# A change to a kernel

A Trainium2 kernel in Tile for eight cores. Each change is traced through the code before it is run; then its result is given, and at the end why.

## The inputs

From the reference program:

~~~python
kernel_name = 'mk_vit_tower_d1_tok_img768_r4_a7be16'
~~~

The reference program's inputs, by name, type and shape, before any split over the cores:

~~~text
x: bfloat16 [64, 3, 224, 224]
L0_tok_ln1_g: bfloat16 [768]
L0_tok_ln1_b: bfloat16 [768]
L0_tok_W: bfloat16 [768, 192]
L0_tok_b: bfloat16 [192]
L0_tok_ln2_g: bfloat16 [192]
L0_tok_ln2_b: bfloat16 [192]
L0_attn_w_qkv: bfloat16 [576, 192]
L0_attn_b_qkv: bfloat16 [576]
L0_attn_w_proj: bfloat16 [192, 192]
L0_attn_b_proj: bfloat16 [192]
L0_ffn_ln1_g: bfloat16 [192]
L0_ffn_ln1_b: bfloat16 [192]
L0_ffn_in_w: bfloat16 [576, 192]
L0_ffn_in_b: bfloat16 [576]
L0_ffn_out_w: bfloat16 [192, 192]
L0_ffn_out_b: bfloat16 [192]
L0_ffn_mlp_w1: bfloat16 [192, 768]
L0_ffn_mlp_b1: bfloat16 [768]
L0_ffn_mlp_w2: bfloat16 [768, 192]
L0_ffn_mlp_b2: bfloat16 [192]
L0_ffn_ln2_g: bfloat16 [192]
L0_ffn_ln2_b: bfloat16 [192]
L0_ffn_gate_w: bfloat16 [4, 192]
L0_ffn_gate_b: bfloat16 [4]
L0_ffn_exp_w1: bfloat16 [4, 192, 768]
L0_ffn_exp_b1: bfloat16 [4, 768]
L0_ffn_exp_w2: bfloat16 [4, 768, 192]
L0_ffn_exp_b2: bfloat16 [4, 192]
~~~

## The kernel

This version passes the check below.

~~~python
from itertools import chain
from concourse import mybir
from concourse.masks import make_identity
F32 = mybir.dt.float32
BF = mybir.dt.bfloat16
ALU = mybir.AluOpType
ACTF = mybir.ActivationFunctionType
NG = 2
NT = 7
P = 112
D = 192
GC = NT * P
EPS = 1e-5
CHUNKS = ((0, 4), (4, 3))
def input_shard_spec():
    return {"x": (("core_a", "core_b", "hbm"), None, None, None)}
class Kern:
    def __init__(self, tc, ins, outs):
        self.tc, self.nc, self.ins, self.out = tc, tc.nc, ins, outs[0]
    def tile(self, shape, dt, name):
        return self.const.tile(shape, dt, name=name)
    def padded(self, shape, name, ones=False, eng=None):
        t = self.tile(shape, BF, name)
        flat = t[96:128].rearrange("p a b c -> p (a b c)" if len(shape) == 4 else "p a b -> p (a b)" if len(shape) == 3 else "p a b c d -> p (a b c d)")
        (eng or self.nc.vector).memset(flat.bitcast(F32), 0.0)
        if ones:
            flat = t[96:97, 1].rearrange("p a b -> p (a b)") if len(shape) == 4 else t[96:97, 1]
            (eng or self.nc.vector).memset(flat.bitcast(mybir.dt.uint32), 0x3F803F80)
        return t
    def mm(self, shape, dt, name):
        return self.pmm.tile(shape, dt, name=name, tag="mm")
    def load_x(self, g, X):
        for b in range(4):
            for wh in range(2):
                for c in range(3):
                    src = self.ins["x"][4 * g + b, c, :, wh * P:wh * P + P].rearrange("(h q) w -> h q w", q=16)
                    lo = 56 * wh + 14 * b
                    eng = self.nc.sync if g else (self.nc.sync, self.nc.scalar, self.nc.gpsimd)[c]
                    eng.dma_start(out=X[lo:lo + 14, g, c], in_=src)
    def row_bcast(self, name, n=P):
        t = self.tile([n, D], BF, name=f"bc_{name}")
        self.nc.gpsimd.dma_start(out=t[:], in_=self.ins[name][None, :].to_broadcast([n, D]))
        return t
    def setup_a(self):
        nc, ins = self.nc, self.ins
        self.wtg = self.hp.tile([128, 2, 6, D], BF, name="wtg", tag="hT")
        wt = self.wtg[:, 0]
        nc.scalar.dma_start(out=wt.rearrange("r (ph c) e -> r ph c e", ph=2),
                            in_=ins["L0_tok_W"][:, :].rearrange("(ph r c) e -> r ph c e", ph=2, c=3))
        self.g1 = self.tile([128, 6], BF, "g1")
        self.b1 = self.tile([128, 6], BF, "b1")
        for t, n in ((self.g1, "L0_tok_ln1_g"), (self.b1, "L0_tok_ln1_b")):
            nc.scalar.dma_start(out=t[:].rearrange("r (ph c) -> r ph c", ph=2),
                                in_=ins[n][:].rearrange("(ph r c) -> r ph c", ph=2, c=3))
        self.ident = self.tile([128, 128], BF, "ident")
        make_identity(nc, self.ident[:])
        self.ones = self.tile([128, 128], BF, "ones")
        nc.vector.memset(self.ones[:], 1.0)
        self.mhalf = self.tile([P, NT], F32, "mhalf")
        nc.vector.memset(self.mhalf[:], -0.5)
        self.eps = self.tile([P, 1], F32, "eps")
        nc.vector.memset(self.eps[:], EPS)
        junk = self.tile([P, 1], F32, "junk")
        nc.scalar.activation(out=junk[:], in_=self.eps[:], func=ACTF.Sqrt)
    def setup(self):
        nc, ins = self.nc, self.ins
        wt, wg, g1, b1 = self.wtg[:, 0], self.wtg[:, 1], self.g1, self.b1
        nc.vector.tensor_tensor(out=wg, in0=wt, in1=g1[:].unsqueeze(2).to_broadcast([128, 6, D]), op=ALU.mult)
        b1bc = self.work.tile([128, 6, P], BF, name="b1bc", tag="xk")
        nc.vector.tensor_copy(out=b1bc[:], in_=b1[:].unsqueeze(2).to_broadcast([128, 6, P]))
        ps = self.mm([128, 2, D], F32, "ps_c")
        for i in range(6):
            nc.tensor.matmul(ps[:, 0, :], lhsT=self.ones[:], rhs=wg[:, i, :], start=i == 0, stop=i == 5)
        for i in range(6):
            nc.tensor.matmul(ps[:P, 1, :], lhsT=b1bc[:, i, :], rhs=wt[:, i, :], start=i == 0, stop=i == 5)
        cs = self.tmp.tile([128, D], F32, name="cs")
        nc.scalar.mul(cs[:], ps[:, 0, :], 1.0 / 768)
        self.wc = self.tile([128, 6, D + 1], BF, "wc")
        nc.vector.tensor_tensor(out=self.wc[:, :, 0:D], in0=wg, in1=cs[:].unsqueeze(1).to_broadcast([128, 6, D]), op=ALU.subtract)
        nc.vector.memset(self.wc[:, :, D:D + 1], 1.0)
        tb = self.row_bcast("L0_tok_b")
        self.cbc = self.tile([P, D], F32, "cbc")
        nc.vector.tensor_tensor(out=self.cbc[:], in0=ps[:P, 1, :], in1=tb[:], op=ALU.add)
        self.g2 = self.row_bcast("L0_tok_ln2_g")
        self.b2 = self.row_bcast("L0_tok_ln2_b")
        self.turn = 0
        self.wqk = [self.padded([128, 2, 2, 12, 16], f"wqk{l}") for l in range(2)]
        self.wv = [self.padded([128, 2, 12, 16], f"wv{l}") for l in range(2)]
        self.wpt = [self.padded([128, 2, D], f"wpt{l}") for l in range(2)]
        self.xTs = [self.padded([128, 2, GC], f"xT{i}", True, None if i < 2 else nc.gpsimd) for i in range(3)]
        self.ks = [self.padded([128, 2, GC], f"k{i}", eng=nc.gpsimd if i == 0 else None) for i in range(2)]
        self.qm = [self.xp.tile([128, 2, 6, GC], BF, name="qm0", tag="X")]
        nc.gpsimd.memset(self.qm[0][:].rearrange("p a b c -> p (a b c)").bitcast(F32), 0.0)
        self.aTs = [self.padded([128, 2, NT * 2, 56], f"aT{i}", True, nc.gpsimd) for i in range(2)]
        self.gw = self.padded([128, 2, 4], "gw", eng=nc.gpsimd)
        self.w1 = self.padded([128, 2, 5, 768], "w1", eng=nc.gpsimd)
        self.tri = self.tile([P, NT, 4, 4], F32, "tri")
        nc.gpsimd.memset(self.tri[:], 0.0)
        for e in range(1, 4):
            nc.gpsimd.memset(self.tri[:, :, e, 0:e], 1.0)
    def setup_attn(self, l):
        nc, ins = self.nc, self.ins
        wq, bq, wp, bp = (("L0_attn_w_qkv", "L0_attn_b_qkv", "L0_attn_w_proj", "L0_attn_b_proj") if l == 1 else
                          ("L0_ffn_in_w", "L0_ffn_in_b", "L0_ffn_out_w", "L0_ffn_out_b"))
        stage = self.pp.tile([97, 2112], BF, name=f"stage{l}", tag="pt")
        nat = stage[:96, 0:1152].rearrange("r (a k) -> r a k", a=6)
        natp = stage[:96, 1152:1536].rearrange("r (a k) -> r a k", a=2)
        bt = stage[96:97, 1536:2112]
        nc.scalar.dma_start(out=nat, in_=ins[wq][:, :].rearrange("(a r) k -> r a k", r=96))
        nc.scalar.dma_start(out=natp, in_=ins[wp][:, :].rearrange("(a r) k -> r a k", r=96))
        nc.gpsimd.dma_start(out=bt, in_=ins[bq][None, :])
        wqk, wv, wpt = self.wqk[l - 1], self.wv[l - 1], self.wpt[l - 1]
        order = "k (d h) -> k h d" if l == 1 else "k (h d) -> k h d"
        for kk in range(2):
            ps = self.mm([96, 576], BF, "ps_w")
            for a in range(6):
                nc.tensor.transpose(ps[:, a * 96:(a + 1) * 96], nat[:, a, kk * 96:(kk + 1) * 96], self.ident[:96, :96])
            for s in range(3):
                src = ps[:, s * D:(s + 1) * D].rearrange(order, h=12)
                dst = wv[:96, kk] if s == 2 else wqk[:96, kk, s]
                nc.vector.tensor_copy(out=dst, in_=src)
        for s in range(3):
            src = bt[:, s * D:(s + 1) * D].rearrange(order, h=12)
            dst = wv[96:97, 1] if s == 2 else wqk[96:97, 1, s]
            nc.vector.tensor_copy(out=dst, in_=src)
        ps = self.mm([96, 2, D], BF, "ps_wp")
        for kk in range(2):
            for o in range(2):
                nc.tensor.transpose(ps[:, kk, o * 96:(o + 1) * 96], natp[:, o, kk * 96:(kk + 1) * 96], self.ident[:96, :96])
        nc.vector.tensor_copy(out=wpt[:96], in_=ps[:])
        nc.gpsimd.dma_start(out=wpt[96:97, 1, :], in_=ins[bp][None, :])
        return wqk, wv, wpt
    def setup_ffn(self):
        nc, ins = self.nc, self.ins
        w1 = self.w1
        w2 = self.tile([128, 5, 6, D], BF, "w2")
        for kk in range(2):
            nc.sync.dma_start(out=w1[:96, kk, 4, :], in_=ins["L0_ffn_mlp_w1"][kk * 96:(kk + 1) * 96, :])
            nc.sync.dma_start(out=w1[:96, kk, 0:4, :], in_=ins["L0_ffn_exp_w1"][:, kk * 96:(kk + 1) * 96, :].rearrange("e k h -> k e h"))
        nc.gpsimd.dma_start(out=w1[96:97, 1, 4, :], in_=ins["L0_ffn_mlp_b1"][None, :])
        nc.gpsimd.dma_start(out=w1[96:97, 1, 0:4, :], in_=ins["L0_ffn_exp_b1"][:, :][None, :, :])
        nc.sync.dma_start(out=w2[:, 4], in_=ins["L0_ffn_mlp_w2"][:, :].rearrange("(m r) e -> r m e", r=128))
        for e in range(4):
            nc.sync.dma_start(out=w2[:, e], in_=ins["L0_ffn_exp_w2"][e].rearrange("(m r) e -> r m e", r=128))
        self.w2 = w2
        gn = self.tile([4, D], BF, "gn")
        nc.gpsimd.dma_start(out=gn[:], in_=ins["L0_ffn_gate_w"][:, :])
        ps = self.mm([96, 2, 4], BF, "ps_g")
        for kk in range(2):
            nc.tensor.transpose(ps[:, kk, :], gn[:, kk * 96:(kk + 1) * 96], self.ident[:4, :4])
        nc.vector.tensor_copy(out=self.gw[:96], in_=ps[:])
        nc.gpsimd.dma_start(out=self.gw[96:97, 1, :], in_=ins["L0_ffn_gate_b"][None, :])
        self.eb2 = self.tile([4, D], BF, "eb2")
        nc.gpsimd.dma_start(out=self.eb2[:], in_=ins["L0_ffn_exp_b2"][:, :])
        self.mb2 = self.row_bcast("L0_ffn_mlp_b2")
        self.aff = {}
        for k in (1, 2):
            g = self.tile([96, 2, 2], BF, f"aff{k}")
            nc.gpsimd.dma_start(out=g[:, 0, :], in_=ins[f"L0_ffn_ln{k}_g"][:].rearrange("(a r) -> r a", r=96))
            nc.gpsimd.dma_start(out=g[:, 1, :], in_=ins[f"L0_ffn_ln{k}_b"][:].rearrange("(a r) -> r a", r=96))
            gf = self.tile([96, 2, 2], F32, f"afff{k}")
            nc.vector.tensor_copy(out=gf[:], in_=g[:])
            self.aff[k] = gf
    def rsqrt(self, out, var, eps, act=False):
        nc = self.nc
        if act:
            nc.scalar.activation(out=out, in_=var, func=ACTF.Sqrt, bias=self.eps[:])
            nc.vector.reciprocal(out=out, in_=out)
            return
        nc.gpsimd.tensor_scalar(out=out, in0=var, scalar1=eps, scalar2=None, op0=ALU.add)
        nc.gpsimd.tensor_tensor(out=out, in0=out, in1=self.mhalf[:, 0:out.shape[-1]], op=ALU.pow)
    def stats(self, src, t0, n, want_var=False, act=False):
        nc = self.nc
        st = self.work.tile([P, 4, 6], F32, name="st", tag="st")
        mv = self.work.tile([P, 4, 2], F32, name="mv", tag="mv", bufs=4)
        for i in range(n):
            nc.vector.bn_stats(out=st[:, i, :], in_=src[:, t0 + i, :])
            nc.vector.bn_aggr(out=mv[:, i, :], in_=st[:, i, :])
        rs = self.work.tile([P, 4], F32, name="rstd", tag="rstd", bufs=4)
        self.rsqrt(rs[:, 0:n], mv[:, 0:n, 1], EPS, act)
        return (mv[:, :, 0], rs) if not want_var else (mv[:, :, 0], rs, mv[:, :, 1])
    def apply(self, dst, d0, src, t0, n, mean, rstd, act=False):
        nc = self.nc
        if act:
            off = self.work.tile([P, 4], F32, name="off", tag="off")
            nc.vector.scalar_tensor_tensor(out=off[:, 0:n], in0=mean[:, 0:n], scalar=-1.0, in1=rstd[:, 0:n], op0=ALU.mult, op1=ALU.mult)
        for i in range(n):
            if act:
                nc.scalar.activation(out=dst[:, d0 + i, :], in_=src[:, t0 + i, :], func=ACTF.Identity, scale=rstd[:, i:i + 1], bias=off[:, i:i + 1])
            else:
                nc.vector.tensor_scalar(out=dst[:, d0 + i, :], in0=src[:, t0 + i, :], scalar1=mean[:, i:i + 1],
                                        scalar2=rstd[:, i:i + 1], op0=ALU.subtract, op1=ALU.mult)
    def new_xT(self):
        self.turn += 1
        return self.xTs[self.turn % 3]
    def flip(self, xT, src, s0, t0, n, aff=None, img=False):
        nc = self.nc
        for kk in range(2):
            ps = self.mm([96, 4 * P], BF, "psT")
            for i in range(n):
                nc.tensor.transpose(ps[:, i * P:(i + 1) * P], src[:, s0 + i, kk * 96:(kk + 1) * 96], self.ident[:P, :P])
            dst, sp = xT[:96, kk, t0 * P:(t0 + n) * P], ps[:, 0:n * P]
            if img:
                dst = xT[:96, kk, :].rearrange("k (b u h) -> k u b h", b=4, h=14)[:, 2 * t0:2 * (t0 + n)]
                sp = sp.rearrange("k (u b h) -> k u b h", b=4, h=14)
            if aff is None:
                nc.vector.tensor_copy(out=dst, in_=sp)
            else:
                nc.vector.tensor_scalar(out=dst, in0=sp, scalar1=aff[:, 0, kk:kk + 1], scalar2=aff[:, 1, kk:kk + 1],
                                        op0=ALU.mult, op1=ALU.add)
    def tok(self, g, X, h0):
        nc = self.nc
        act = g == 0
        ssq = self.tile([P, NT], F32, f"ssq{g}")
        y = self.big.tile([P, NT, D + 1], F32, name=f"yr{g}", tag="b1")
        for t0, n in CHUNKS:
            for t in range(t0, t0 + n):
                xs = self.work.tile([P, 768], BF, name="xs", tag="xs", bufs=3)
                nc.vector.tensor_copy(out=xs[:].rearrange("p (a w) -> p a w", w=16),
                                      in_=X[:, g, :, :, t * 16:(t + 1) * 16].rearrange("p c q w -> p (c q) w"))
                sq = self.work.tile([P, 768], BF, name="sq", tag="sq", bufs=1)
                nc.scalar.activation(out=sq[:], in_=xs[:], func=ACTF.Square, accum_out=ssq[:, t:t + 1])
                ps = self.mm([128, 6, P], BF, "psX")
                for ph in range(2):
                    for c in range(3):
                        nc.tensor.transpose(ps[:, ph * 3 + c, :], xs[:, c * 256 + ph * 128:c * 256 + (ph + 1) * 128], self.ident[:P, :P])
                xk = self.work.tile([128, 6, P], BF, name="xk", tag="xk")
                nc.vector.tensor_copy(out=xk[:], in_=ps[:])
                py = self.mm([128, 2, 256], F32, "py")
                for i in range(6):
                    nc.tensor.matmul(py[:P, 0, 0:D + 1], lhsT=xk[:, i, :], rhs=self.wc[:, i, :], start=i == 0, stop=i == 5)
                (nc.vector.tensor_copy if g else nc.scalar.copy)(out=y[:, t, :], in_=py[:P, 0, 0:D + 1])
                yield
            m = self.work.tile([P, NT], F32, name="m", tag="m")
            rs = self.work.tile([P, NT], F32, name="rs", tag="rs")
            sl = slice(t0, t0 + n)
            nc.vector.tensor_scalar(out=m[:, 0:n], in0=y[:, sl, D], scalar1=1.0 / 768, scalar2=None, op0=ALU.mult)
            nc.vector.tensor_tensor(out=m[:, 0:n], in0=m[:, 0:n], in1=m[:, 0:n], op=ALU.mult)
            nc.vector.scalar_tensor_tensor(out=rs[:, 0:n], in0=ssq[:, sl], scalar=1.0 / 768, in1=m[:, 0:n], op0=ALU.mult, op1=ALU.subtract)
            self.rsqrt(rs[:, 0:n], rs[:, 0:n], EPS, g == 0)
            for t in range(t0, t0 + n):
                nc.vector.scalar_tensor_tensor(out=y[:, t, 0:D], in0=y[:, t, 0:D], scalar=rs[:, t - t0:t - t0 + 1], in1=self.cbc[:], op0=ALU.mult, op1=ALU.add)
            yield
            z = self.work.tile([P, 4, D], BF, name="z", tag="z")
            mean, rs2 = self.stats(y[:, :, 0:D], t0, n, act=g == 0)
            yield
            self.apply(z, 0, y[:, :, 0:D], t0, n, mean, rs2, act)
            veng = nc.vector if act else nc.gpsimd
            bc = lambda v: v[:].unsqueeze(1).to_broadcast([P, n, D])
            veng.tensor_tensor(out=z[:, 0:n, :], in0=z[:, 0:n, :], in1=bc(self.g2), op=ALU.mult)
            veng.tensor_tensor(out=h0[:, sl, :], in0=z[:, 0:n, :], in1=bc(self.b2), op=ALU.add)
            yield
    def qkv(self, l, g, xT, W, s_):
        nc = self.nc
        wqk, wv, wpt = W
        q = self.qkp.tile([96, 2, GC], BF, name=f"q{l}{g}", tag="q")
        k = self.ks[g]
        qm = self.qm[g]
        for s in range(2):
            for m in range(2):
                for ip in range(2):
                    ps = self.mm([96, 392], F32, "psqk")
                    cols = slice(ip * 392, ip * 392 + 392)
                    for kk in range(2):
                        nc.tensor.matmul(ps[:], lhsT=wqk[:, kk, s].rearrange("k h d -> k (h d)")[:, m * 96:(m + 1) * 96],
                                         rhs=xT[:, kk, cols], start=kk == 0, stop=kk == 1)
                    if s and l == 1 and g == 0:
                        nc.scalar.copy(k[:96, m, cols], ps[:])
                    else:
                        nc.vector.tensor_copy(out=(k if s else q)[:96, m, cols], in_=ps[:])
                    yield
                if s == 0:
                    for i in range(6):
                        nc.sync.dma_start(out=qm[16 * i:16 * i + 16, m, i, :], in_=q[16 * i:16 * i + 16, m])
        v = self.qkp.tile([P, 4, 2, 12, 17], BF, name=f"v{l}{g}", tag="v")
        nc.gpsimd.memset(v[:, :, :, :, 16:17], 1.0)
        for b in range(4):
            ps = self.mm([P, 2, D], F32, "psv")
            for ch in range(2):
                for kk in range(2):
                    lhs = xT[:, kk, b * 196 + 84 * ch:b * 196 + 84 * ch + P]
                    nc.tensor.matmul(ps[:, ch, :], lhsT=lhs, rhs=wv[:, kk].rearrange("k h d -> k (h d)"), start=kk == 0, stop=kk == 1)
            nc.vector.tensor_copy(out=v[:, b, :, :, 0:16], in_=ps[:].rearrange("p c (h d) -> p c h d", d=16))
            yield
        s_.update(k=k, qm=qm, v=v, wpt=wpt)
    def core(self, g, s_):
        nc = self.nc
        k, qm, v = s_["k"], s_["qm"], s_["v"]
        aT = self.aTs[g]
        for b in range(4):
            po = self.ppo.tile([128, 2, 12, 17], F32, name="po", tag="po")
            for m in range(2):
                for pr in range(3):
                    S = self.psS.tile([128, 2, 512], F32, name="S", tag="S")
                    for ch in range(2):
                        nc.tensor.matmul(S[:P, ch, 0:392], lhsT=k[:, m, b * 196 + 84 * ch:b * 196 + 84 * ch + P],
                                         rhs=qm[:, m, 2 * pr:2 * pr + 2, b * 196:(b + 1) * 196], start=True, stop=True)
                    pt = self.pp.tile([P, 2, 392], BF, name="pt", tag="pt")
                    nc.scalar.activation(out=pt[:], in_=S[:P, :, 0:392], func=ACTF.Exp, scale=0.25)
                    for i in range(2):
                        h = 6 * m + 2 * pr + i
                        for qc in range(2):
                            for ch in range(2):
                                kn = 84 if ch == 0 else P
                                c0 = i * 196 + 68 * qc
                                nc.tensor.matmul(po[:, qc, h, :], lhsT=pt[:kn, ch, c0:c0 + 128], rhs=v[:kn, b, ch, h, :],
                                                 start=ch == 0, stop=ch == 1, skip_group_check=True)
                    yield
            rec = self.work.tile([128, 2, 12, 1], F32, name="rec", tag="rec")
            nc.vector.reciprocal(out=rec[:], in_=po[:, :, :, 16:17])
            at = self.work.tile([128, 2, 12, 16], BF, name="at", tag="at")
            nc.vector.tensor_tensor(out=at[:], in0=po[:, :, :, 0:16], in1=rec[:].to_broadcast([128, 2, 12, 16]), op=ALU.mult)
            pt = self.mm([96, 2, 2, 128], BF, "pat")
            for kk in range(2):
                for qc in range(2):
                    nc.tensor.transpose(pt[:, kk, qc, :], at[:, qc].rearrange("p h d -> p (h d)")[:, kk * 96:(kk + 1) * 96], self.ident[:])
            for qc, (u0, u1, c0) in enumerate(((0, 9, 0), (9, 14, 58))):
                nc.vector.tensor_copy(out=aT[:96, :, u0:u1, b * 14:(b + 1) * 14],
                                      in_=pt[:, :, qc, c0:c0 + 14 * (u1 - u0)].rearrange("k a (u h) -> k a u h", h=14))
    def add_proj(self, g, s_, res, out):
        nc = self.nc
        aT, wpt = self.aTs[g], s_["wpt"]
        for t0 in range(0, NT, 2):
            n = min(2, NT - t0)
            ps = self.mm([P, 2, D], F32, "psp")
            for i in range(n):
                t = t0 + i
                for kk in range(2):
                    nc.tensor.matmul(ps[:, i, :], lhsT=aT[:, kk, 2 * t:2 * t + 2, :].rearrange("k u p -> k (u p)"), rhs=wpt[:, kk, :], start=kk == 0, stop=kk == 1)
            nc.vector.tensor_tensor(out=out[:, t0:t0 + n, :], in0=ps[:, 0:n, :], in1=res[:, t0:t0 + n, :], op=ALU.add)
            yield
    def expert(self, e, xT, t0, n):
        nc = self.nc
        hT = self.hp.tile([128, 6, 4 * P], BF, name="hT", tag="hT")
        N = n * P
        for mp in range(3):
            S = self.psS.tile([128, 2, 512], F32, name="S", tag="S")
            for i in range(2):
                m = 2 * mp + i
                for kk in range(2):
                    nc.tensor.matmul(S[:, i, 0:N], lhsT=self.w1[:, kk, e, m * 128:(m + 1) * 128],
                                     rhs=xT[:, kk, t0 * P:t0 * P + N], start=kk == 0, stop=kk == 1)
            nc.scalar.activation(out=hT[:, 2 * mp:2 * mp + 2, 0:N], in_=S[:, :, 0:N], func=ACTF.Gelu)
        return hT
    def w2mm(self, e, hT, ps, i):
        for m in range(6):
            self.nc.tensor.matmul(ps, lhsT=hT[:, m, i * P:(i + 1) * P], rhs=self.w2[:, e, m, :], start=m == 0, stop=m == 5)
    def ffn_in(self, g, s_):
        nc = self.nc
        x1 = s_["x1"]
        s_["xT"] = xT = self.new_xT()
        for t0, n in CHUNKS:
            self.flip(xT, x1, t0, t0, n)
            yield
        s_["x1b"] = x1b = self.big.tile([P, NT, D], F32, name=f"x1b{g}", tag="b1")
        nc.gpsimd.tensor_tensor(out=x1b[:], in0=x1[:], in1=self.mb2[:].unsqueeze(1).to_broadcast([P, NT, D]), op=ALU.add)
        yield
    def mlp(self, g, s_):
        nc = self.nc
        xT, x2, h1 = s_["xT"], s_["x1b"], s_["h1"]
        xTe = s_["xTe"] = self.new_xT()
        xm = self.work.tile([P, NT, D], BF, name=f"xm{g}", tag="xn")
        hs, ms = [], []
        for t0, n in CHUNKS:
            hs.append(self.expert(4, xT, t0, n))
            yield
        for hT, (t0, n) in zip(hs, CHUNKS):
            for i in range(n):
                ps = self.mm([P, D], F32, "psm")
                self.w2mm(4, hT, ps[:], i)
                nc.vector.tensor_tensor(out=x2[:, t0 + i, :], in0=ps[:], in1=x2[:, t0 + i, :], op=ALU.add)
            ms.append(self.stats(x2, t0, n))
            yield
        for (mean, rs), (t0, n) in zip(ms, CHUNKS):
            self.apply(xm, t0, x2, t0, n, mean, rs)
            self.flip(xTe, xm, t0, t0, n, self.aff[2])
            yield
        nc.gpsimd.tensor_tensor(out=x2[:], in0=x2[:], in1=h1[:], op=ALU.add)
    def gate(self, g, s_):
        nc = self.nc
        xT, base, h1 = s_["xTe"], s_["x1b"], s_["h1"]
        pg = self.mm([P, NT, 4], F32, "pg")
        for t in range(NT):
            for kk in range(2):
                nc.tensor.matmul(pg[:, t, :], lhsT=xT[:, kk, t * P:(t + 1) * P], rhs=self.gw[:, kk, :], start=kk == 0, stop=kk == 1)
        W = lambda n, s: self.work.tile(s, F32, name=f"{n}{g}", tag=n)
        yield
        lg = W("lg", [P, NT, 4])
        nc.vector.tensor_copy(out=lg[:], in_=pg[:])
        sh = [P, NT, 4, 4]
        le, lo = lg[:].unsqueeze(3).to_broadcast(sh), lg[:].unsqueeze(2).to_broadcast(sh)
        c1, c2 = W("c1", sh), W("c2", sh)
        nc.vector.tensor_tensor(out=c1[:], in0=lo, in1=le, op=ALU.is_gt)
        nc.vector.tensor_tensor(out=c2[:], in0=lo, in1=le, op=ALU.is_equal)
        nc.vector.tensor_tensor(out=c2[:], in0=c2[:], in1=self.tri[:], op=ALU.mult)
        nc.vector.tensor_tensor(out=c1[:], in0=c1[:], in1=c2[:], op=ALU.add)
        sel, tmp, ss = W("sel", [P, NT, 4]), W("tmp", [P, NT, 4]), W("ss", [P, NT, 1])
        nc.vector.reduce_sum(out=sel[:].unsqueeze(3), in_=c1[:], axis=mybir.AxisListType.X)
        nc.vector.tensor_scalar(out=sel[:], in0=sel[:], scalar1=1.5, scalar2=None, op0=ALU.is_lt)
        nc.vector.tensor_tensor(out=tmp[:], in0=sel[:], in1=lg[:], op=ALU.mult)
        nc.vector.reduce_sum(out=ss[:], in_=tmp[:], axis=mybir.AxisListType.X)
        nc.vector.scalar_tensor_tensor(out=tmp[:], in0=ss[:].to_broadcast([P, NT, 4]), scalar=-0.5, in1=lg[:], op0=ALU.mult, op1=ALU.add)
        yield
        nc.scalar.activation(out=tmp[:], in_=tmp[:], func=ACTF.Tanh)
        nc.vector.tensor_scalar(out=tmp[:], in0=tmp[:], scalar1=0.5, scalar2=0.5, op0=ALU.mult, op1=ALU.add)
        gt = W("gt", [P, NT, 4])
        nc.vector.tensor_tensor(out=gt[:], in0=tmp[:], in1=sel[:], op=ALU.mult)
        gb = self.work.tile([P, NT, 4], BF, name=f"gb{g}", tag="gb")
        nc.vector.tensor_copy(out=gb[:], in_=gt[:])
        pgt = self.mm([4, GC], BF, "pgt")
        for t in range(NT):
            nc.tensor.transpose(pgt[:, t * P:(t + 1) * P], gb[:, t, :], self.ident[:P, :P])
        yield
        gT = self.work.tile([4, GC], BF, name=f"gT{g}", tag="gT")
        nc.vector.tensor_copy(out=gT[:], in_=pgt[:])
        for t0 in range(0, NT, 2):
            n = min(2, NT - t0)
            ps = self.mm([P, 2, D], F32, "psb")
            for i in range(n):
                nc.tensor.matmul(ps[:, i, :], lhsT=gT[:, (t0 + i) * P:(t0 + i + 1) * P], rhs=self.eb2[:], start=True, stop=True)
            nc.vector.tensor_tensor(out=base[:, t0:t0 + n, :], in0=ps[:, 0:n, :], in1=base[:, t0:t0 + n, :], op=ALU.add)
        s_["gt"] = gt
    def experts(self, g, s_):
        nc = self.nc
        xT, base, res = s_["xTe"], s_["x1b"], s_["h0"]
        def second(e, hT, t0, n):
            gt = s_["gt"]
            for i in range(n):
                ps = self.mm([P, D], F32, "pse")
                self.w2mm(e, hT, ps[:], i)
                t = t0 + i
                nc.vector.scalar_tensor_tensor(out=(res if e == 3 else base)[:, t, :], in0=ps[:], scalar=gt[:, t, e:e + 1],
                                               in1=base[:, t, :], op0=ALU.mult, op1=ALU.add)
        last = None
        for t0, n in CHUNKS:
            for e in range(4):
                hT = self.expert(e, xT, t0, n)
                if last:
                    second(*last)
                last = (e, hT, t0, n)
                yield
        second(*last)
    def share(self, g, res):
        nc, tc = self.nc, self.tc
        every = self.xp.tile([P, 8, NT * D], BF, name=f"every{g}", tag="X")
        with tc.collective(replica_groups=[list(range(8))], shared_outs=[every[:]], sems=1) as cc:
            (recv,) = cc.sems
            inc = cc.remote_dma_broadcast_einops(every[:], res[:].rearrange("p t e -> p (t e)"), remote_sem=recv, repeat="R p f -> S p R f")
            cc.wait_inc(recv, 16, acquire=[every[:]])
        for r in range(8):
            for wh in range(2):
                out = self.out[8 * r + 4 * g:8 * r + 4 * g + 4].rearrange("b (h w t) e -> w (b h) (t e)", w=2, t=NT)[wh]
                (nc.sync if wh == 0 else nc.scalar).dma_start(out=out, in_=every[56 * wh:56 * wh + 56, r])
    def run(self):
        nc, tc = self.nc, self.tc
        with (tc.sbuf_pool(name="const", bufs=1) as self.const, tc.sbuf_pool(name="xp", bufs=2) as self.xp,
              tc.sbuf_pool(name="work", bufs=2) as self.work, tc.sbuf_pool(name="tmp", bufs=1) as self.tmp, tc.sbuf_pool(name="big", bufs=2) as self.big, tc.sbuf_pool(name="xt", bufs=2) as self.xt,
              tc.sbuf_pool(name="qkp", bufs=2) as self.qkp, tc.sbuf_pool(name="pp", bufs=4) as self.pp,
              tc.sbuf_pool(name="hp", bufs=3) as self.hp,
              tc.psum_pool(name="psS", bufs=2) as self.psS, tc.psum_pool(name="pmm", bufs=2) as self.pmm,
              tc.psum_pool(name="ppo", bufs=2) as self.ppo):
            X = self.xp.tile([P, NG, 3, 16, P], BF, name="X", tag="X")
            self.setup_a()
            self.load_x(0, X)
            self.setup()
            W1 = self.setup_attn(1)
            self.load_x(1, X)
            st = [dict(h0=self.tile([P, NT, D], BF, f"h0_{g}"), h1=self.tile([P, NT, D], BF, f"h1_{g}")) for g in range(NG)]
            A, B = st
            def first(g):
                yield from self.tok(g, X, st[g]["h0"])
                if g == 1:
                    qm = self.xp.tile([128, 2, 6, GC], BF, name="qm1", tag="X")
                    nc.gpsimd.memset(qm[:].rearrange("p a b c -> p (a b c)").bitcast(F32), 0.0)
                    self.qm.append(qm)
                yield from self.prep1(g, st[g], W1)
            def second(g):
                yield from self.add_proj(g, st[g], st[g]["h0"], st[g]["h1"])
                yield from self.prep2(g, st[g], W2[0])
            def third(g):
                yield from self.add_proj(g, st[g], st[g]["x"], st[g]["x1"])
                yield from self.ffn_in(g, st[g])
            W2 = []
            def late():
                W2.append(self.setup_attn(2))
                self.setup_ffn()
                yield
            self.weave(first(0), None)
            self.weave(self.core(0, A), chain(first(1), late()), 1.5)
            self.weave(self.core(1, B), second(0), 1.3)
            self.weave(self.core(0, A), second(1), 1.3)
            self.weave(self.core(1, B), third(0), 0.5)
            def go(gen, n=1):
                for _ in range(n):
                    next(gen, None)
            mA, mB, gA, gB, eA = self.mlp(0, A), self.mlp(1, B), self.gate(0, A), self.gate(1, B), self.experts(0, A)
            go(mA, 2)
            self.weave(third(1), None)
            go(mA, 2)
            go(mB)
            go(mA)
            go(mB)
            go(mA, 2)
            go(gA)
            go(mB)
            go(gA)
            go(mB)
            go(eA)
            go(gA, 2)
            go(mB)
            go(eA)
            go(mB, 2)
            go(gB)
            go(eA)
            go(gB)
            go(eA)
            go(gB)
            go(eA)
            go(gB)
            self.weave(eA, None)
            self.share(0, A["h0"])
            self.weave(self.experts(1, B), None)
            self.share(1, B["h0"])
    def weave(self, main, side, ratio=0.0):
        due = 0.0
        for _ in main:
            due += ratio
            while side is not None and due >= 1.0:
                due -= 1.0
                next(side, None)
        for _ in side or ():
            pass
    def prep1(self, g, s_, W):
        h0 = s_["h0"]
        xn = self.work.tile([P, NT, D], BF, name=f"xa{g}", tag="xn")
        xT = self.new_xT()
        for t0, n in CHUNKS:
            mean, rs = self.stats(h0, t0, n, act=g == 0)
            yield
            self.apply(xn, t0, h0, t0, n, mean, rs, g == 0)
            self.flip(xT, xn, t0, t0, n, img=True)
            yield
        yield from self.qkv(1, g, xT, W, s_)
    def prep2(self, g, s_, W):
        nc = self.nc
        h1 = s_["h1"]
        s_["x"] = x = self.work.tile([P, NT, D], BF, name=f"x{g}", tag="x")
        s_["x1"] = self.work.tile([P, NT, D], BF, name=f"x1{g}", tag="x1")
        xn = self.work.tile([P, NT, D], BF, name=f"xb{g}", tag="xn")
        xT = self.new_xT()
        mv = s_["mv"] = self.work.tile([P, NT, 2], F32, name=f"mv2{g}", tag="mv2")
        for t0, n in CHUNKS:
            st = self.work.tile([P, 4, 6], F32, name="st", tag="st")
            for i in range(n):
                nc.vector.bn_stats(out=st[:, i, :], in_=h1[:, t0 + i, :])
                nc.vector.bn_aggr(out=mv[:, t0 + i, :], in_=st[:, i, :])
            r2 = self.work.tile([P, 4], F32, name=f"r2{g}", tag="r2")
            nc.gpsimd.tensor_scalar(out=r2[:, 0:n], in0=mv[:, t0:t0 + n, 1], scalar1=1.0 + EPS, scalar2=EPS * EPS, op0=ALU.mult, op1=ALU.add)
            nc.gpsimd.tensor_tensor(out=r2[:, 0:n], in0=r2[:, 0:n], in1=self.mhalf[:, 0:n], op=ALU.pow)
            yield
            self.apply(xn, t0, h1, t0, n, mv[:, t0:t0 + n, 0], r2)
            yield
            self.flip(xT, xn, t0, t0, n, self.aff[1], img=True)
            yield
        yield from self.qkv(2, g, xT, W, s_)
        rs = self.work.tile([P, NT], F32, name=f"rx{g}", tag="rx")
        self.rsqrt(rs[:], mv[:, :, 1], EPS)
        for t in range(NT):
            nc.gpsimd.tensor_scalar(out=x[:, t, :], in0=h1[:, t, :], scalar1=mv[:, t, 0:1], scalar2=rs[:, t:t + 1], op0=ALU.subtract, op1=ALU.mult)
        yield
def kernel(tc, ins, outs):
    Kern(tc, ins, outs).run()
~~~

## The check

Each version is built for the chip and then run in the instruction-level simulator with its race detector on. The run must end, and the outputs must be finite and agree with the reference within bounds. A version can fail by a data race, a semaphore race, a deadlock, NaN or inf, wrong values, a read of memory that it has not written, or a refusal by the build. The simulator fills memory that was never written with NaN and refuses most reads of bytes that still belong to an earlier tile. Tile gives a tile its slot at its first write; tiles of one tag take their slots in the order in which the code first writes them, while other ready work may be reordered; a deadlock over slots is found when the kernel is built.

## Change 1, to the kernel above

~~~diff
--- before.py
+++ after.py
@@ -185,7 +185,7 @@
             off = self.work.tile([P, 4], F32, name="off", tag="off")
             nc.vector.scalar_tensor_tensor(out=off[:, 0:n], in0=mean[:, 0:n], scalar=-1.0, in1=rstd[:, 0:n], op0=ALU.mult, op1=ALU.mult)
         for i in range(n):
-            if act:
+            if act and i % 2:
                 nc.scalar.activation(out=dst[:, d0 + i, :], in_=src[:, t0 + i, :], func=ACTF.Identity, scale=rstd[:, i:i + 1], bias=off[:, i:i + 1])
             else:
                 nc.vector.tensor_scalar(out=dst[:, d0 + i, :], in0=src[:, t0 + i, :], scalar1=mean[:, i:i + 1],
@@ -220,7 +220,7 @@
                                       in_=X[:, g, :, :, t * 16:(t + 1) * 16].rearrange("p c q w -> p (c q) w"))
                 sq = self.work.tile([P, 768], BF, name="sq", tag="sq", bufs=1)
                 nc.scalar.activation(out=sq[:], in_=xs[:], func=ACTF.Square, accum_out=ssq[:, t:t + 1])
-                ps = self.mm([128, 6, P], BF, "psX")
+                ps = self.psS.tile([128, 6, P], BF, name="psX", tag="S")
                 for ph in range(2):
                     for c in range(3):
                         nc.tensor.transpose(ps[:, ph * 3 + c, :], xs[:, c * 256 + ph * 128:c * 256 + (ph + 1) * 128], self.ident[:P, :P])
@@ -256,15 +256,16 @@
         q = self.qkp.tile([96, 2, GC], BF, name=f"q{l}{g}", tag="q")
         k = self.ks[g]
         qm = self.qm[g]
+        early = l == 1 and g == 0
         for s in range(2):
             for m in range(2):
                 for ip in range(2):
-                    ps = self.mm([96, 392], F32, "psqk")
+                    ps = self.psS.tile([96, 392], F32, name="psqk", tag="S") if early and ip else self.mm([96, 392], F32, "psqk")
                     cols = slice(ip * 392, ip * 392 + 392)
                     for kk in range(2):
                         nc.tensor.matmul(ps[:], lhsT=wqk[:, kk, s].rearrange("k h d -> k (h d)")[:, m * 96:(m + 1) * 96],
                                          rhs=xT[:, kk, cols], start=kk == 0, stop=kk == 1)
-                    if s and l == 1 and g == 0:
+                    if early and (m + ip) % 2:
                         nc.scalar.copy(k[:96, m, cols], ps[:])
                     else:
                         nc.vector.tensor_copy(out=(k if s else q)[:96, m, cols], in_=ps[:])
@@ -275,12 +276,12 @@
         v = self.qkp.tile([P, 4, 2, 12, 17], BF, name=f"v{l}{g}", tag="v")
         nc.gpsimd.memset(v[:, :, :, :, 16:17], 1.0)
         for b in range(4):
-            ps = self.mm([P, 2, D], F32, "psv")
+            ps = self.psS.tile([P, 2, D], F32, name="psv", tag="S") if early and b % 2 else self.mm([P, 2, D], F32, "psv")
             for ch in range(2):
                 for kk in range(2):
                     lhs = xT[:, kk, b * 196 + 84 * ch:b * 196 + 84 * ch + P]
                     nc.tensor.matmul(ps[:, ch, :], lhsT=lhs, rhs=wv[:, kk].rearrange("k h d -> k (h d)"), start=kk == 0, stop=kk == 1)
-            nc.vector.tensor_copy(out=v[:, b, :, :, 0:16], in_=ps[:].rearrange("p c (h d) -> p c h d", d=16))
+            (nc.scalar.copy if early and b % 2 else nc.vector.tensor_copy)(out=v[:, b, :, :, 0:16], in_=ps[:].rearrange("p c (h d) -> p c h d", d=16))
             yield
         s_.update(k=k, qm=qm, v=v, wpt=wpt)
     def core(self, g, s_):
@@ -485,8 +486,13 @@
                 W2.append(self.setup_attn(2))
                 self.setup_ffn()
                 yield
-            self.weave(first(0), None)
-            self.weave(self.core(0, A), chain(first(1), late()), 1.5)
+            f0, f1 = first(0), first(1)
+            for _ in range(10):
+                next(f0)
+            self.weave(f0, self.head(f1, 10), 0.6)
+            junk = self.tile([P, 1], F32, "junk2")
+            nc.scalar.activation(out=junk[:], in_=self.eps[:], func=ACTF.Exp)
+            self.weave(self.core(0, A), chain(f1, late()), 1.5)
             self.weave(self.core(1, B), second(0), 1.3)
             self.weave(self.core(0, A), second(1), 1.3)
             self.weave(self.core(1, B), third(0), 0.5)
@@ -521,6 +527,10 @@
             self.share(0, A["h0"])
             self.weave(self.experts(1, B), None)
             self.share(1, B["h0"])
+    def head(self, gen, n):
+        for _ in range(n):
+            next(gen)
+            yield
     def weave(self, main, side, ratio=0.0):
         due = 0.0
         for _ in main:
~~~

### Trace

1. The hunks in order.
   - `apply`: with `act`, odd `i` runs on ScalarE and even `i` on VectorE.
   - `tok`: `psX` moves from `pmm` tag "mm" to `psS` tag "S".
   - `qkv`, projections: a new flag `early = l == 1 and g == 0`; `psqk` uses tag "S" when `early and ip`; the evacuation test changes from `s and l == 1 and g == 0` to `early and (m + ip) % 2`.
   - `qkv`, values: for odd `b` when early, `psv` uses tag "S" and a ScalarE copy.
   - `run`: 10 steps of `f0`, then `f0` woven with 10 steps of `f1` at 0.6; a `junk2` Exp; then `core(0)` with the rest of `f1` and `late()`.
   - `head`: a new generator that steps another one n times.

2. `apply`. Could the split leave a row of `dst` unwritten? For n = 4, i = 0 and 2 take `tensor_scalar` and i = 1 and 3 take the activation; for n = 3 only i = 1 is on ScalarE. `off[:, 0:n]` is still written whole before the loop. Both branches compute (x - mean) * rstd, since bias = -mean * rstd. Every row is written, so this closes.

3. `psX` in tag "S". Does it fit, and does PSUM hold? The largest tile of the tag is [128, 2, 512] F32, 4096 bytes or two banks. `psX` is 6 * 112 * 2 = 1344 bytes, inside the first bank. `psS` takes 2 * 2 = 4 banks, `pmm` 2, and `ppo` 2 at 2 * 12 * 17 * 4 = 1632 bytes each: 8 in all, as before. `psqk` at 392 * 4 = 1568 bytes and `psv` at 2 * 192 * 4 = 1536 bytes also stay in one bank. The transposes write even, contiguous runs of 112 bf16, which the Trainium skill's PSUM page names as the shape that lands at the addressed elements. Closed.

4. Slots and the weave. Can the new order make a tag wait on itself? `tok` yields 4 + 3 = 7 times for the first chunk and 3 + 3 = 6 for the second, 13 in all.
   - Ten steps of `f0` end after its seventh `psX`. The remainder is 3 yields of `tok`, 4 of `prep1` and 8 + 4 of `qkv`, which is 19; 19 * 0.6 = 11.4, so all 10 steps of `head` are issued.
   - Those 10 steps take `f1` through its first chunk and three tiles of the second, so all seven of its `psX` are issued before `core(0)` asks for S.
   - `yr0` and `yr1` take the two slots of "b1". `mv` and `rstd` have 4 slots and at most one pair per stream is pending across a yield. Each "S" and "mm" tile is evacuated in the step that fills it.
   - `qm1`, which needs an X slot, is first written after `tok(1)` ends, so after the last read of `X`.
   
   No cycle appears.

5. `turn` and `xTs`. Does interleaving swap transposed buffers? `new_xT` is first called in `prep1(0)`, giving index 1; `prep1(1)` lies beyond 13 steps of `f1` and calls it later, giving index 2. The same order as before, so this closes.

6. `qkv`, projections, with l = 1, g = 0, so `early` is true. The lines are `if early and (m + ip) % 2: nc.scalar.copy(k[:96, m, cols], ps[:])` and otherwise `out=(k if s else q)[:96, m, cols]`. Does the ScalarE branch still run only for s = 1?
   - s = 0, m = 0, ip = 0: sum 0, VectorE writes `q[:, 0, 0:392]`.
   - s = 0, m = 0, ip = 1: sum 1, ScalarE writes the query projection into `k[:96, 0, 392:784]`; `q[:, 0, 392:784]` gets nothing.
   - s = 0, m = 1, ip = 0: sum 1, ScalarE writes `k[:96, 1, 0:392]`; `q[:, 1, 0:392]` gets nothing.
   - s = 0, m = 1, ip = 1: sum 2, VectorE writes `q[:, 1, 392:784]`.
   - s = 1: all four blocks of `k` are written, two by each engine, over the stray query values.
   
   So `k` ends right, its overwrites being same-tile dependencies that Tile orders, but half of `q` has no writer.

7. Who reads the missing half? Still under `if s == 0`, after each m, `nc.sync.dma_start(out=qm[16 * i:16 * i + 16, m, i, :], in_=q[16 * i:16 * i + 16, m])` reads all 784 columns. For m = 0, i = 0 it reads `q[0:16, 0, 0:784]`, of which 392:784 was never written. Could an earlier tile have left finite bytes there? `q` of l = 1, g = 0 is the first tile of tag "q" in `qkp`, and the pools are all open together, so its slot has no earlier owner. No memset of `q` exists; the memset of `qm[0]` covers the destination, not the source. The bytes are the simulator's NaN fill. All twelve DMAs (two m, six i) meet such columns.

8. Consequence if the read were let through. `core(0)` multiplies `qm[:, m, 2*pr:2*pr+2, b*196:(b+1)*196]`; b = 2 and 3 for m = 0 and b = 0 and 1 for m = 1 fall in the unwritten halves. Scores become NaN, Exp keeps NaN, and `po` carries it into `h1` and the output. The same fault seen later, so it ranks second.

9. `psv` and `junk2`. The ScalarE copy reads PSUM and writes bf16 into SBUF columns 0:16; the GpSimd memset owns column 16. `junk2` reads `eps`, written in `setup_a`. `head` calls `next` on a generator with more than 10 yields, so it never runs dry. All close.

10. Weighing. The lost `s` condition is certain on every schedule: half of the first `q` tile is read by DMA with no write behind it. Nothing found earlier stops the build. The forecast is a read of never-written memory; NaN downstream is the alternative way the same fault would be reported.

Verdict before the run: it reads memory that it has not written, or goes out of bounds (chance of passing: 3 in 100).

### Result

The version read memory that it had not written, or went out of bounds.

~~~text
concourse.bass_interp.WorkerFailure: Worker process crashed during simulation: 1 (exit code 1), 2 (exit code 1), 3 (exit code 1), 4 (exit code 1), 5 (exit code 1), 6 (exit code 1), 7 (exit code 1), 8 (exit code 1)
Worker 1 raised RuntimeError: Attempt to read data for sbuf tensor q10_662 (id: 104) accessed memory that's partially uninitialized
(The other workers' errors are in this exception's `raised`, and on stderr.)
~~~

## Trying a fix

Steps 6 and 7 of the trace found this fault: tensor `q10_662` is the tile `q10` (l = 1, g = 0), and "partially uninitialized" matches its halves `q[:, 0, 392:784]` and `q[:, 1, 0:392]`, whose ScalarE copies name `k`. A repair must choose the destination by `s`.

~~~diff
--- before.py
+++ after.py
@@ -267,5 +267,5 @@
                                          rhs=xT[:, kk, cols], start=kk == 0, stop=kk == 1)
                     if early and (m + ip) % 2:
-                        nc.scalar.copy(k[:96, m, cols], ps[:])
+                        nc.scalar.copy((k if s else q)[:96, m, cols], ps[:])
                     else:
                         nc.vector.tensor_copy(out=(k if s else q)[:96, m, cols], in_=ps[:])
~~~

With the destination chosen by `s`, all four blocks of `q` and all four of `k` have a writer before the twelve DMAs read `q`, and the split over two engines stays. The copy keeps its shape and dtypes. The remaining risk is a second fault that the crash hid, in the order of slots under the interleaved `f0` and `f1`, such as "X", "S" or `work` tiles; the recount of step 4 shows no cycle. Chance of passing: 88 in 100.

The patched version passed the check.

The pass confirms that choosing the destination by `s` closes the read; the patched version was not run on a chip. The try's order of writes was stated too broadly: both `q` blocks of one m are written before the six DMAs of that m, while the blocks of `k` are written in the later pass s = 1, after all twelve DMAs in the code, and these do not read `k`. Nor could the crash have hidden a deadlock over slots, since that is found at the build and the failing version had been built. It cures the fault, adds no order beyond what the right writes need, and gives up nothing of the change: ScalarE still takes two query blocks. It is not the only repair: putting `s` back into the condition would also cure it, but would return those blocks to VectorE. The other hunks passed only together with this one, so no run proves them singly.

## Why change 1 failed

The rule that decides is the check's own: a `dma_start` that reads SBUF bytes that were never written stops the run. Before the change, the term `s` in `if s and l == 1 and g == 0` protected these lines, because only key blocks reached the copy whose destination is fixed to `k`.

A chip would be harmed by the code alone: half of the queries would be whatever bytes SBUF held, so group 0's attention would be wrong (not run).

The trace in hindsight. The forecast was right. Step 6 decided it, by running the four (m, ip) pairs for s = 0, and step 7 found the DMA that reads the gap.

Step 4's count was checked again: "The remainder is 3 yields of `tok`, 4 of `prep1` and 8 + 4 of `qkv`, which is 19". `tok` yields 7 + 6 = 13 times, and ten `next` calls leave 3. `prep1` yields 2 + 2 times, so 3 + 4 + 12 = 19 stands. "after its seventh `psX`" also holds: four tiles and three more yields make seven, then three tiles follow.

Two sentences of step 4 hold only for the generators woven there. Elsewhere `mlp` keeps two `mv` and `rstd` pairs pending across a yield, and `gate` yields between filling `pg` or `pgt` and copying it out. The change does not touch those stages.

The failing version had been built, so it had no deadlock over slots; its run stopped at the first fault and left the later accesses open. The patched version, with the other hunks unchanged, passed, which settles these for the simulator.

To carry over. When a branch that picks the evacuating engine loses a term of its condition, check that the destination hard-coded in that branch still fits every case now reaching it, and list each block's writer before the next full-width read.
